# A change to a kernel

A Trainium2 kernel in raw Bass. Each change is traced through the code before it is run; then its result is given, and at the end why.

## The inputs

From the reference program:

~~~python
kernel_name = 'mk_recurrent_d2_jaxref_r8_415e50'
~~~

The reference program's inputs, by name, type and shape:

~~~text
L0_attn_x: float32 [8, 512, 128]
L0_attn_Wg: float32 [128, 128]
L0_attn_bg: float32 [128]
L0_attn_Wv: float32 [128, 128]
L0_attn_bv: float32 [128]
L0_attn_Wd: float32 [128, 128]
L0_attn_bd: float32 [128]
L0_ffn_macro_w: float32 [128, 4]
L0_ffn_micro_w: float32 [4, 128, 2]
L0_ffn_gate_w: float32 [8, 128, 256]
L0_ffn_up_w: float32 [8, 128, 256]
L0_ffn_down_w: float32 [8, 256, 128]
L1_attn_Wq: float32 [128, 128]
L1_attn_bq: float32 [128]
L1_attn_Wk: float32 [128, 128]
L1_attn_bk: float32 [128]
L1_attn_Wv: float32 [128, 128]
L1_attn_bv: float32 [128]
L1_attn_Wo: float32 [128, 128]
L1_attn_bo: float32 [128]
L1_ffn_gate_w: float32 [8, 128]
L1_ffn_w1: float32 [8, 128, 128]
L1_ffn_w2: float32 [8, 128, 128]
L1_ffn_w3: float32 [8, 128, 128]
L1_ffn_w1s: float32 [1, 128, 128]
L1_ffn_w2s: float32 [1, 128, 128]
L1_ffn_w3s: float32 [1, 128, 128]
~~~

## The kernel

This version passes the check below. Parts that the changes do not touch are left out, as marked.

~~~python
from contextlib import ExitStack
import concourse.bass as bass
from concourse import mybir
ALU = mybir.AluOpType
ACT = mybir.ActivationFunctionType
AX_X = mybir.AxisListType.X
F32 = mybir.dt.float32
I32 = mybir.dt.int32
U32 = mybir.dt.uint32
P = 128
SEQS = 8
TPS = 4
SEQ = TPS * P
TILES = SEQS * TPS
HALVES = 2
HT = TILES // HALVES
HSEQ = SEQS // HALVES
GROUPS = 4
EPG = 2
F0 = 256
FT = HT + GROUPS - 1
SORTED = HALVES * FT
ROW = P + EPG
HC = EPG * F0 // P
E1 = 8
PAIRS = E1 // 2
UNITS = PAIRS + 1
USEQ = UNITS * TPS
GU0 = EPG * F0
W0 = 2 * GU0 + HC * P
NR = GROUPS + GROUPS * EPG
RING = 3
BANKS = (0, 1, 7)
SCORE_BANKS = (6, 4, 5, 6)
EXP_AT = 15
DVE_TURNS = (14, 15)
LN_EPS = 1e-5
TOPK_EPS = 1e-9
ATT_EPS = 1e-6
MAGIC = float(1 << 23)
C_ID, C_LOWER, C_CAUSAL, C_ONES = (i * P for i in range(4))
C_FALL = C_CAUSAL + SEQ
C_TILE = C_FALL + E1
CONSTS = C_TILE + FT
def gated_recurrent_moe_two_layers(
    nc, x, consts, router0, attn0_w, attn0_b, experts0,
    attn1_w, attn1_b, wo1, bo1, w13, w2, out,
):
    ctx = ExitStack()
    with ctx:
        def sb(name, shape, dt=F32):
            return ctx.enter_context(nc.sbuf_tensor(name, shape, dt))
        def sem(name):
            return ctx.enter_context(nc.semaphore(name))
        sorted_rows = nc.dram_tensor("sorted_rows", [SORTED * P, ROW], F32, kind="Internal").ap()
        sorted_y = nc.dram_tensor("sorted_y", [SORTED * P, P], F32, kind="Internal").ap()
# ... lines 57 to 60 left out
        ps = ctx.enter_context(nc.psum_tensor("ps", [P, 8, 512], F32))
# ... lines 62 to 64 left out
        ones = cst[:, C_ONES:C_ONES + P]
        fall = cst[:, C_FALL:C_FALL + E1]
        r0 = sb("r0", [P, NR])
        a0w = sb("a0w", [P, 3 * P])
# ... lines 69 to 74 left out
        wo = sb("wo", [P, P])
        bo = sb("bo", [P, P])
        w13s = sb("w13s", [P, (2 * E1 + 2) * P])
        w2s = sb("w2s", [P, (E1 + 1) * P])
        vg_w = sb("vg_w", [P, P + E1])
        bv_wo = sb("bv_wo", [P, P])
        bv_cols = sb("bv_cols", [P, P])
        minus_half = sb("minus_half", [P, 2 * TPS])
        minus_one = sb("minus_one", [P, 1])
        zero_rows = sb("zero_rows", [P, 2 * ROW])
        warm = sb("warm", [P, 1])
        xa = sb("xa", [P, TILES, P])
        xnT = sb("xnT", [P, SEQS * SEQ])
        sorted_sb = sb("sorted_sb", [P, FT + TILES, ROW])
        rows = sorted_sb[:, FT:FT + TILES, :]
        slot = sb("slot", [P, TILES], U32)
        group = sb("group", [1, SORTED], I32)
        sT = sb("sT", [P, TILES, P])
        ya = xnT[:, :].rearrange("p (t d) -> p t d", d=P)
# ... lines 94 to 133 left out
        xn1 = sb("xn1", [P, TPS, P])
        xn1T = sb("xn1T", [P, SEQ])
        xc = sb("xc", [P, TPS, P])
        expq, linq = tg, tv
        qT = sb("qT", [P, SEQ])
        kT = sb("kT", [P, SEQ])
        vo = sb("vo", [P, TPS, P + 1])
        at = xnb[:, :, :].rearrange("p (s t) d -> p s (t d)", s=TPS)
        lg = sb("lg", [P, TPS, E1])
        e1 = sb("e1", [P, TPS, E1])
        pr = sb("pr", [P, TPS, E1])
        rq = sb("rq", [P, TPS, E1])
        oh1 = sb("oh1", [P, TPS, E1])
        oh2 = sb("oh2", [P, TPS, E1])
        rm = sb("rm", [P, TPS])
        rs = sb("rs", [P, TPS])
        score = sb("score", [P, TPS, E1])
        den = sb("den", [P, TPS])
        s1 = sb("s1", [P, TPS, P])
        sg1 = sb("sg1", [P, RING, 2 * P])
        h1 = sb("h1", [P, RING, 2 * P])
        h1T = sb("h1T", [P, 2, 2 * P])
        gf = sb("gf", [P, 2, P])
        of = sb("of", [P, 2, P])
        xo = sb("xo", [P, 2, P])
        names = """dummy_set warm x_in consts_in attn0_in attn1_in experts0_in experts1_in zeroed zero_tile pool_const
            chain vars rstds normed turned xnT_ready routed lgT_ready lg_turned scored rows_ready
            counted placed slots_ready group_ready bias0_ready bias1_ready
            rec_mm rec_act rec_x rec_scan rec_turned rec_out fused fused_out
            f_row f_turned f_w f_xT f_gate f_up f_sg f_h f_hT f_hTs f_down f_y gathered
            c_chain c_gy c_var c_rstd c_xn c_turned c_xT c_copy c_q c_k c_lin c_expq c_qkT
            c_v c_lg c_lgm c_exp c_scores c_a c_at c_num c_den c_s1
            m_gu m_sg m_h m_hT m_hTs m_y m_gf m_of m_xo""".split()
        s = {n: sem(n) for n in names}
        sorted_in = [sem(f"sorted_in{h}") for h in range(HALVES)]
        y_stored = [sem(f"y_stored{h}") for h in range(HALVES)]
        o_stored = [sem(f"o_stored{i}") for i in range(2)]
        def wait(eng, name, value):
            if not (isinstance(value, int) and value <= 0):
                eng.wait_ge(s[name] if isinstance(name, str) else name, value)
        FREE = 16
        scattered = [sem(f"scattered{h}") for h in range(HALVES)]
        def tile_of(tiles, n):
            return tiles[bass.ds(n, 1)].rearrange("o p c -> (o p) c")
        def seq_of(tiles, q):
            return tiles[:, bass.ds(q * TPS, TPS), :]
        def tile_at(tiles, n):
            return tiles[:, bass.ds(n, 1), :].rearrange("p o c -> p (o c)")
        def before_in_ring(j, u):
            if u >= RING:
                return USEQ * j + u - RING + 1
            if isinstance(j, int) and j == 0:
                return 0
            return USEQ * (j - 1) + max(v for v in range(USEQ) if v % RING == u) + 1
        block = ctx.enter_context(nc.Block())
        @block.sync
        def _(sp):
            for q in range(HSEQ):
                sp.dma_start(xa[:, TPS * q:TPS * (q + 1), :], x_t[q]).then_inc(s["x_in"], 16)
            sp.dma_start(cst[:, :], consts).then_inc(s["consts_in"], 16)
            sp.dma_start(r0[:, :], router0).then_inc(s["consts_in"], 16)
            sp.wait_ge(s["x_in"], 16 * HSEQ)
            for q in range(HSEQ, SEQS):
                sp.dma_start(xa[:, TPS * q:TPS * (q + 1), :], x_t[q]).then_inc(s["x_in"], 16)
            sp.dma_start(a0w[:, :], attn0_w).then_inc(s["attn0_in"], 16)
            sp.dma_start(a0b[:, :], attn0_b).then_inc(s["attn0_in"], 16)
            sp.wait_ge(s["zero_tile"], 1)
            sp.dma_start(sorted_rows.rearrange("(p n r) c -> p n (r c)", p=P, r=2),
                         zero_rows[:, :].unsqueeze(1).broadcast_to([P, SORTED // 2, 2 * ROW])).then_inc(s["zeroed"], 16)
            for to, src in ((a1w, attn1_w), (a1b, attn1_b), (wo, wo1), (bo, bo1)):
                sp.dma_start(to[:, :], src).then_inc(s["attn1_in"], 16)
            sp.dma_start(w0s[:, :], experts0).then_inc(s["experts0_in"], 16)
            sp.dma_start(vg_w[:, P:P + E1], w13[:, (2 * E1 + 2) * P:]).then_inc(s["experts1_in"], 16)
            sp.dma_start(w13s[:, :], w13[:, 0:(2 * E1 + 2) * P]).then_inc(s["experts1_in"], 16)
            sp.dma_start(w2s[:, :], w2).then_inc(s["experts1_in"], 16)
            for h in range(HALVES):
                sp.wait_ge(scattered[h], 16 * HT)
                n = slice(FT * h, FT * (h + 1))
                sp.dma_start(sorted_sb[:, n, :], rows_t[:, n, :]).then_inc(sorted_in[h], 16)
            for h in range(HALVES):
                sp.wait_ge(s["f_y"], FT * (h + 1))
                n = slice(FT * h, FT * (h + 1))
                sp.dma_start(y_t[:, n, :], sorted_sb[:, n, 0:P]).then_inc(y_stored[h], 16)
            with sp.Fori(0, SEQS) as b:
                for t in range(TPS):
                    sp.wait_ge(s["m_xo"], b * TPS + t + 1)
                    sp.dma_start(tile_of(out_t, b * TPS + t), xo[:, t % 2, :]).then_inc(o_stored[t % 2], 16)
            for par in range(2):
                sp.wait_ge(o_stored[par], FREE + 16 * TILES // 2)
            for h in range(HALVES):
                sp.wait_ge(y_stored[h], 16)
        @block.gpsimd
        def _(pool):
            pool.memset(minus_half[:, :], -0.5).then_inc(s["pool_const"], 1)
            pool.memset(zero_rows[:, :], 0.0).then_inc(s["zero_tile"], 1)
            pool.memset(vo[:, :, P:P + 1], 1.0).then_inc(s["pool_const"], 1)
            pool.memset(minus_one[:, :], -1.0).then_inc(s["pool_const"], 1)
            pool.wait_ge(s["pool_const"], 3)
            for i in range(2 * HALVES):
                pool.wait_ge(s["vars"], i + 1)
                if i >= 2:
                    pool.wait_ge(s["normed"], 2 * (i - 1))
                part = slice((i % 2) * 2 * TPS, (i % 2 + 1) * 2 * TPS)
                pool.tensor_tensor(rstd[:, part], var[:, part], minus_half[:, :], ALU.pow).then_inc(s["rstds"], 1)
            pool.wait_ge(s["zeroed"], 16)
            for h in range(HALVES):
                pool.wait_ge(s["slots_ready"], h + 1)
                pool.wait_ge(s["rows_ready"], HSEQ * (h + 1))
                for t in range(HT * h, HT * (h + 1)):
                    pool.indirect_dma_start(
                        sorted_rows, bass.IndirectOffsetOnAxis(ap=slot[:, t:t + 1], axis=0),
                        rows[:, t, :], None).then_inc(scattered[h], 16)
            def gather(b):
                if b % HSEQ == 0:
                    pool.wait_ge(y_stored[b // HSEQ], 16)
                if b > 0:
                    pool.wait_ge(s["gathered"], 16 * TPS * b)
                for t in range(TPS * b, TPS * (b + 1)):
                    pool.indirect_dma_start(
                        ya[:, t, :], None, sorted_y[0:FT * P * (b // HSEQ + 1)],
                        bass.IndirectOffsetOnAxis(ap=slot[:, t:t + 1], axis=0)).then_inc(s["gathered"], 16)
            def row_at_hand(n, par):
                wait(pool, "f_turned", n - 1)
                wait(pool, "f_w", n - 1)
                pool.tensor_copy(srow[:, par, :], tile_at(sorted_sb, n)).then_inc(s["f_row"], 1)
            def rows_at_hand(i):
                for par in range(2):
                    row_at_hand(2 * i + par, par)
            mid = FT // 2
            pool.wait_ge(sorted_in[0], 16)
            rows_at_hand(0)
            with pool.Fori(1, mid) as i:
                rows_at_hand(i)
            pool.wait_ge(sorted_in[1], 16)
            late = SORTED // 2 - HSEQ
            with pool.Fori(mid, late) as i:
                rows_at_hand(i)
            for b in range(HSEQ):
                rows_at_hand(late + b)
                gather(b)
            gather(HSEQ)
            for b in range(SEQS):
                pool.wait_ge(s["c_var"], b + 1)
                pool.tensor_tensor(rstd1[:, :], var1[:, :], minus_half[:, 0:TPS], ALU.pow).then_inc(s["c_rstd"], 1)
                if HSEQ + 1 + b < SEQS:
                    gather(HSEQ + 1 + b)
                pool.wait_ge(s["c_xT"], b + 1)
                for t in range(TPS):
                    if b > 0:
                        pool.wait_ge(s["m_gu"], USEQ * (b - 1) + UNITS * (t + 1))
                    pool.tensor_copy(xc[:, t, :], xn1T[:, t * P:(t + 1) * P]).then_inc(s["c_copy"], 1)
        @block.scalar
        def _(act):
            act.wait_ge(s["dummy_set"], 1)
            nc.scalar.activation(dummy[:, 1:2], dummy[:, 0:1], ACT.Silu).then_inc(s["warm"], 1)
            def xnT_out(h, j):
                act.wait_ge(s["turned"], HSEQ * h + j + 1)
                q = HSEQ * h + j
                nc.scalar.copy(xnT[:, q * SEQ:(q + 1) * SEQ], ps[:, j, :]).then_inc(s["xnT_ready"], 1)
            def lgT_out(h, j):
                act.wait_ge(s["routed"], HSEQ * h + j + 1)
                if HSEQ * h + j >= 2:
                    act.wait_ge(s["lg_turned"], HSEQ * h + j - 1)
                nc.scalar.copy(lgT[:, j % 2, :], ps[0:NR, 4 + j % 2, :]).then_inc(s["lgT_ready"], 1)
# ... lines 298 to 313 left out
            def rec_tanh(q, par):
                act.wait_ge(s["rec_mm"], q + 1)
                wait(act, "rec_scan", q - 1)
                nc.scalar.activation(tg[:, par, :], ps[:, 3 * par, :], ACT.Tanh, bias=a0bh[:, 0:1], scale=0.5)
                nc.scalar.activation(tv[:, par, :], ps[:, 3 * par + 1, :], ACT.Tanh, bias=a0b[:, 1:2])
                nc.scalar.activation(td[:, par, :], ps[:, 3 * par + 2, :], ACT.Tanh, bias=a0bh[:, 2:3],
                                     scale=0.5).then_inc(s["rec_act"], 1)
            def rec_out(q, par):
                act.wait_ge(s["rec_turned"], q + 1)
                nc.scalar.copy(seq_of(sT, q), ps[:, 6 + par, :].rearrange("p (t d) -> p t d", d=P)).then_inc(s["rec_out"], 1)
            def rec_pair(i):
                rec_tanh(2 * i, 0)
                if not (isinstance(i, int) and i == 0):
                    rec_out(2 * i - 1, 1)
                rec_tanh(2 * i + 1, 1)
                rec_out(2 * i, 0)
# ... lines 330 to 333 left out
            def sxT_out(n, par):
                act.wait_ge(s["f_turned"], n + 1)
                nc.scalar.copy(sxT[:, par, :], ps[:, 7, 0:P]).then_inc(s["f_xT"], 1)
            def gate_silu(n, par):
                act.wait_ge(s["f_gate"], n + 1)
                wait(act, "f_h", n - 1)
                nc.scalar.activation(sg0[:, par, :], ps[:, par, :], ACT.Silu).then_inc(s["f_sg"], 1)
            def h0T_out(n, par):
                act.wait_ge(s["f_hT"], n + 1)
                nc.scalar.copy(h0T[:, par, :], ps[:, 4 + par, :]).then_inc(s["f_hTs"], 1)
            def experts0_slot(n, par, before=1, after=1):
                gate_silu(n, par)
                if after:
                    sxT_out(n + 1, 1 - par)
                if before:
                    h0T_out(n - 1, 1 - par)
# ... lines 350 to 358 left out
            def front(k, u):
                if u == 0:
                    act.wait_ge(s["gathered"], 16 * TPS * (k + 1))
                    nc.scalar.activation(gy[:, :].rearrange("p (t d) -> p t d", d=P), seq_of(ya, k),
                                         ACT.Silu).then_inc(s["c_gy"], 1)
                if u == 8:
                    act.wait_ge(s["c_turned"], k + 1)
                    wait(act, "c_copy", TPS * k)
                    nc.scalar.copy(xn1T[:, :], ps[:, 4, :]).then_inc(s["c_xT"], 1)
                for at_u, i, name in ((10, 0, "c_q"), (11, 1, "c_k")):
                    if u == at_u:
                        act.wait_ge(s[name], k + 1)
                        nc.scalar.activation(linq[:, i, :], ps[:, 5 + i, :], ACT.Identity,
                                             bias=a1b1[:, i:i + 1]).then_inc(s["c_lin"], 1)
                if u == EXP_AT:
                    act.wait_ge(s["c_lin"], 2 * (k + 1))
                    for i in range(2):
                        nc.scalar.activation(expq[:, i, :], linq[:, i, :], ACT.Exp,
                                             bias=minus_one[:, 0:1]).then_inc(s["c_expq"], 1)
                    act.wait_ge(s["c_lgm"], k + 1)
                    nc.scalar.activation(e1[:, :, :], lg[:, :, :], ACT.Exp).then_inc(s["c_exp"], 1)
            def unit_silu(j, u):
                t, p = divmod(u, UNITS)
                n = USEQ * j + u
                if u == 0:
                    act.wait_ge(s["c_scores"], j + 1)
                act.wait_ge(s["m_gu"], n + 1)
                wait(act, "m_h", before_in_ring(j, u))
                bank = ps[:, BANKS[u % RING], :]
                if p < PAIRS:
                    for e in range(2):
                        last = nc.scalar.activation(sg1[:, u % RING, e * P:(e + 1) * P], bank[:, e * P:(e + 1) * P],
                                                    ACT.Silu, scale=score[:, t, 2 * p + e:2 * p + e + 1])
                else:
                    last = nc.scalar.activation(sg1[:, u % RING, 0:P], bank[:, 0:P], ACT.Silu)
                last.then_inc(s["m_sg"], 1)
            def unit_hT(j, u):
                n = USEQ * j + u
                w = 2 * P if u % UNITS < PAIRS else P
                act.wait_ge(s["m_hT"], n + 1)
                if u - 1 in DVE_TURNS:
                    act.wait_ge(s["m_hTs"], n)
                nc.scalar.copy(h1T[:, u % 2, 0:w], ps[:, 2, 0:w]).then_inc(s["m_hTs"], 1)
            def final_silu(j, t):
                act.wait_ge(s["m_y"], USEQ * j + UNITS * (t + 1))
                if t >= 2:
                    act.wait_ge(s["m_of"], TPS * j + t - 1)
                else:
                    wait(act, "m_of", TPS * j + t - 1)
                nc.scalar.activation(gf[:, t % 2, :], ps[:, 3, 0:P], ACT.Silu).then_inc(s["m_gf"], 1)
            def step(k, fronts=True, tiles=True, before=True):
                for u in range(USEQ):
                    if tiles:
                        unit_silu(k - 1, u)
                        if (before or u >= 2) and u - 2 not in DVE_TURNS:
                            unit_hT(k - 1, u - 2)
                        if (u - 2) % UNITS == 0 and (before or u > 2):
                            final_silu(k - 1, (u - 2) // UNITS - 1)
                    if fronts:
                        front(k, u)
            act.wait_ge(s["bias1_ready"], 1)
            act.wait_ge(s["pool_const"], 3)
            step(0, tiles=False)
            step(1, before=False)
            with act.Fori(2, SEQS) as k:
                step(k)
            step(SEQS, fronts=False)
            unit_hT(SEQS - 1, USEQ - 2)
            unit_hT(SEQS - 1, USEQ - 1)
            final_silu(SEQS - 1, TPS - 1)
        @block.tensor
        def _(pe):
            pe.wait_ge(s["consts_in"], 32)
            def turn_xn(h, j):
                pe.wait_ge(s["normed"], HSEQ * h + j + 1)
                for t in range(TPS):
                    last = pe.transpose(ps[:, j, t * P:(t + 1) * P], xnb[:, TPS * j + t, :], ident)
                last.then_inc(s["turned"], 1)
            def route(h, j):
                q = HSEQ * h + j
                pe.wait_ge(s["xnT_ready"], q + 1)
                if q >= 2:
                    pe.wait_ge(s["lgT_ready"], q - 1)
                pe.matmul(ps[0:NR, 4 + j % 2, :], r0[:, :], xnT[:, q * SEQ:(q + 1) * SEQ],
                          start=True, stop=True).then_inc(s["routed"], 1)
            def turn_logits(h, j):
                pe.wait_ge(s["lgT_ready"], HSEQ * h + j + 1)
                if h > 0 and j == 0:
                    pe.wait_ge(s["scored"], h)
                for t in range(TPS):
                    c = (TPS * j + t) * NR
                    last = pe.transpose(ps[:, 6, c:c + NR], lgT[:, j % 2, t * P:(t + 1) * P], ident[0:NR, 0:NR])
                last.then_inc(s["lg_turned"], 1)
            for h in range(HALVES):
                turn_xn(h, 0)
                turn_xn(h, 1)
                route(h, 0)
                route(h, 1)
                turn_xn(h, 2)
                turn_xn(h, 3)
                turn_logits(h, 0)
                turn_logits(h, 1)
                route(h, 2)
                route(h, 3)
                turn_logits(h, 2)
# ... lines 464 to 468 left out
            def rec_project(q, par):
                wait(pe, "rec_act", q - 1)
                for i in range(3):
                    last = pe.matmul(ps[:, 3 * par + i, :], a0w[:, i * P:(i + 1) * P],
                                     xnT[:, bass.ds(q * SEQ, SEQ)], start=True, stop=True)
                last.then_inc(s["rec_mm"], 1)
            def rec_turn(q, par):
                pe.wait_ge(s["rec_scan"], q + 1)
                for t in range(TPS):
                    last = pe.transpose(ps[:, 6 + par, t * P:(t + 1) * P], scan[:, par, t * P:(t + 1) * P], ident)
                last.then_inc(s["rec_turned"], 1)
            def rec_pair(i):
                rec_project(2 * i, 0)
                if not (isinstance(i, int) and i == 0):
                    rec_turn(2 * i - 1, 1)
                rec_project(2 * i + 1, 1)
                rec_turn(2 * i, 0)
# ... lines 486 to 498 left out
            def group_of(reg):
                return pe.snap(reg, min_val=0, max_val=(GROUPS - 1) * W0)
            def turn_rows(n, par):
                pe.wait_ge(s["f_row"], n + 1)
                pe.transpose(ps[:, 7, 0:P], srow[:, par, 0:P], ident).then_inc(s["f_turned"], 1)
            def gate(n, par):
                g = group_of(at_hand[par])
                pe.wait_ge(s["f_xT"], n + 1)
                pe.matmul(ps[:, par, :], sxT[:, par, :], w0s[:, bass.ds(g, GU0)],
                          start=True, stop=True).then_inc(s["f_gate"], 1)
            def up(n, par):
                g = group_of(at_hand[par])
                pe.matmul(ps[:, 2 + par, :], sxT[:, par, :], w0s[:, bass.ds(g + GU0, GU0)],
                          start=True, stop=True).then_inc(s["f_up"], 1)
            def turn_h0(n, par):
                pe.wait_ge(s["f_h"], n + 1)
                for c in range(HC):
                    last = pe.transpose(ps[:, 4 + par, c * P:(c + 1) * P], h0[:, par, c * P:(c + 1) * P], ident)
                last.then_inc(s["f_hT"], 1)
            def down(n, par):
                g = group_of(behind[par])
                pe.wait_ge(s["f_hTs"], n + 1)
                wait(pe, "f_y", n)
                for c in range(HC):
                    last = pe.matmul(ps[:, 6, 0:P], h0T[:, par, c * P:(c + 1) * P],
                                     w0s[:, bass.ds(g + 2 * GU0 + c * P, P)], start=(c == 0), stop=(c == HC - 1))
                last.then_inc(s["f_down"], 1)
            def experts0_slot(n, par, before=2, after=1):
                gate(n, par)
                if before > 1:
                    down(n - 2, par)
                pe.reg_mov(behind[par], at_hand[par])
                if after:
                    turn_rows(n + 1, 1 - par)
                up(n, par)
                if after:
                    pe.reg_load(at_hand[1 - par], group[0:1, bass.ds(n + 1, 1)])
                if before > 0:
                    turn_h0(n - 1, 1 - par)
# ... lines 538 to 552 left out
            def front(k, u):
                if u == 8:
                    pe.wait_ge(s["c_xn"], k + 1)
                    for t in range(TPS):
                        last = pe.transpose(ps[:, 4, t * P:(t + 1) * P], xn1[:, t, :], ident)
                    last.then_inc(s["c_turned"], 1)
                if u == 10:
                    pe.wait_ge(s["c_xT"], k + 1)
                    wait(pe, "c_s1", k)
                    pe.matmul(ps[:, 5, :], a1w[:, 0:P], xn1T[:, :], start=True, stop=True).then_inc(s["c_q"], 1)
                if u == 11:
                    pe.matmul(ps[:, 6, :], a1w[:, P:2 * P], xn1T[:, :], start=True, stop=True).then_inc(s["c_k"], 1)
                for at_u, bank, pair in ((12, 4, 0), (13, 5, 1)):
                    if u == at_u:
                        if pair:
                            pe.wait_ge(s["c_lin"], 2 * k + 1)
                        for t in (2 * pair, 2 * pair + 1):
                            o = (t % 2) * (P + E1)
                            last = pe.matmul(ps[:, bank, o:o + P + E1], xn1T[:, t * P:(t + 1) * P], vg_w[:, :],
                                             start=True, stop=True)
                        last.then_inc(s["c_v"], 1)
            def scores(k, sr):
                if sr == 0:
                    pe.wait_ge(s["c_qkT"], 2 * (k + 1))
                    pe.wait_ge(s["c_lg"], 2 * (k + 1))
                if sr == 3:
                    pe.wait_ge(s["c_at"], TPS * k + 1)
                pe.matmul(ps[:, SCORE_BANKS[sr], 0:SEQ - sr * P], kT[:, sr * P:(sr + 1) * P], qT[:, sr * P:SEQ],
                          start=True, stop=True).then_inc(s["c_a"], 1)
            def attend(j):
                pe.wait_ge(s["c_at"], TPS * (j + 1))
                for c in range(TPS):
                    o = (c % 2) * (P + 1)
                    for sr in range(c + 1):
                        last = pe.matmul(ps[:, 5 + c // 2, o:o + P + 1], at[:, sr, c * P:(c + 1) * P], vo[:, sr, :],
                                         start=(sr == 0), stop=(sr == c))
                last.then_inc(s["c_num"], 1)
            def unit_gu(j, u):
                t, p = divmod(u, UNITS)
                w = 4 * P if p < PAIRS else 2 * P
                if p == 0:
                    pe.wait_ge(s["c_copy"], TPS * j + t + 1)
                wait(pe, "m_h", before_in_ring(j, u))
                pe.matmul(ps[:, BANKS[u % RING], 0:w], xc[:, t, :], w13s[:, 4 * P * p:4 * P * p + w],
                          start=True, stop=True).then_inc(s["m_gu"], 1)
            def unit_turn(j, u):
                n = USEQ * j + u
                pe.wait_ge(s["m_h"], n + 1)
                wait(pe, "m_hTs", n)
                for e in range(2 if u % UNITS < PAIRS else 1):
                    last = pe.transpose(ps[:, 2, e * P:(e + 1) * P], h1[:, u % USEQ % RING, e * P:(e + 1) * P], ident)
                last.then_inc(s["m_hT"], 1)
            def unit_down(j, u):
                t, p = divmod(u, UNITS)
                n = USEQ * j + u
                pe.wait_ge(s["m_hTs"], n + 1)
                if p == 0:
                    pe.wait_ge(s["m_gf"], FREE + TPS * j + t)
                for e in range(2 if p < PAIRS else 1):
                    last = pe.matmul(ps[:, 3, 0:P], h1T[:, u % 2, e * P:(e + 1) * P],
                                     w2s[:, (2 * p + e) * P:(2 * p + e + 1) * P],
                                     start=(p == 0 and e == 0), stop=(p == PAIRS))
                last.then_inc(s["m_y"], 1)
            def step(k, fronts=True, tiles=True, before=True):
                for u in range(USEQ):
                    if tiles:
                        unit_gu(k - 1, u)
                        if before or u >= 2:
                            unit_turn(k - 1, u - 2)
                        if 1 <= u <= TPS:
                            scores(k - 1, u - 1)
                        if before or u >= 3:
                            unit_down(k - 1, u - 3)
                        if u == TPS + 2:
                            attend(k - 1)
                    if fronts:
                        front(k, u)
# ... lines 630 to 640 left out
        def _(dve):
            chain = [0]
            def link(ins):
                chain[0] += 1
                ins.then_inc(s["chain"], 1)
                dve.wait_ge(s["chain"], chain[0])
            nc.vector.memset(dummy[:, :], 0.0).then_inc(s["dummy_set"], 1)
# ... lines 648 to 650 left out
            def stats(h):
                dve.wait_ge(s["x_in"], 16 * HSEQ * (h + 1))
                for i in range(2):
# ... lines 654 to 660 left out
                    nc.vector.tensor_scalar(var[:, r.start:r.stop], mv[:, r.start:r.stop, 1], LN_EPS, None,
                                            ALU.add).then_inc(s["vars"], 1)
            def normalise(h):
                if h > 0:
                    dve.wait_ge(s["turned"], HSEQ * h)
                    dve.wait_ge(s["rows_ready"], HSEQ * h)
                for j in range(HSEQ):
                    if j % 2 == 0:
                        dve.wait_ge(s["rstds"], 2 * h + j // 2 + 1)
                    for t in range(TPS * j, TPS * (j + 1)):
                        last = nc.vector.tensor_scalar(xnb[:, t, :], xa[:, HT * h + t, :], mv[:, t, 0:1], rstd[:, t:t + 1],
                                                       ALU.subtract, ALU.mult)
                    last.then_inc(s["normed"], 1)
# ... lines 674 to 730 left out
            dve.wait_ge(s["attn0_in"], 32)
            nc.vector.tensor_scalar(a0bh[:, :], a0b[:, :], 0.5, None, ALU.mult).then_inc(s["bias0_ready"], 1)
            dve.wait_ge(s["attn1_in"], 16 * 4)
            nc.vector.tensor_scalar(a1b1[:, :], a1b[:, 0:2], 1.0, None, ALU.add)
            nc.vector.tensor_scalar(bv_cols[:, :], ones, a1b[:, 2:3], None, ALU.mult).then_inc(s["bias1_ready"], 1)
            slots(1)
            def rec_scan(q, par):
                dve.wait_ge(s["rec_act"], q + 1)
                nc.vector.tensor_scalar(td[:, par, :], td[:, par, :], 0.499, 0.5, ALU.mult, ALU.add).then_inc(s["rec_x"], 1)
                nc.vector.scalar_tensor_tensor(tg[:, par, :], tg[:, par, :], 1.0, tv[:, par, :],
                                               ALU.add, ALU.mult).then_inc(s["rec_x"], 1)
                dve.wait_ge(s["rec_x"], 2 * q + 2)
                wait(dve, "rec_turned", q - 1)
                nc.vector.tensor_tensor_scan(scan[:, par, :], td[:, par, :], tg[:, par, :], 0.0,
                                             ALU.mult, ALU.add).then_inc(s["rec_scan"], 1)
            def rec_pair(i):
                rec_scan(2 * i, 0)
                rec_scan(2 * i + 1, 1)
# ... lines 749 to 754 left out
            def weights(n, par):
                dve.wait_ge(s["f_row"], n + 1)
                wait(dve, "f_h", n - 1)
                nc.vector.tensor_copy(sw[:, par, :], srow[:, par, P:ROW]).then_inc(s["f_w"], 1)
            def hidden(n, par):
                dve.wait_ge(s["f_sg"], n + 1)
                wait(dve, "f_hT", n - 1)
                dve.wait_ge(s["f_w"], n + 1)
                dve.wait_ge(s["f_up"], n + 1)
                for e in range(EPG):
                    c = slice(e * F0, (e + 1) * F0)
                    last = nc.vector.scalar_tensor_tensor(h0[:, par, c], sg0[:, par, c], sw[:, par, e:e + 1],
                                                          ps[:, 2 + par, c], ALU.mult, ALU.mult)
                last.then_inc(s["f_h"], 1)
            def result(n):
                dve.wait_ge(s["f_down"], n + 1)
                nc.vector.tensor_copy(tile_at(sorted_sb, n)[:, 0:P], ps[:, 6, 0:P]).then_inc(s["f_y"], 1)
            def experts0_slot(n, par, before=2, after=1):
                if after:
                    weights(n + 1, 1 - par)
                if before > 1:
                    result(n - 2)
                hidden(n, par)
            weights(0, 0)
            experts0_slot(0, 0, before=0)
            experts0_slot(1, 1, before=1)
            with dve.Fori(1, SORTED // 2 - 1) as i:
                experts0_slot(2 * i, 0)
                experts0_slot(2 * i + 1, 1)
            experts0_slot(SORTED - 2, 0)
            experts0_slot(SORTED - 1, 1, after=0)
            result(SORTED - 2)
            result(SORTED - 1)
            R_AT = (1, 1, 1, 1, 0, 0, 0, 0, 0, 0, 0, 0, 0, 0, 1, 0, 0, 4, 4, 8)
            R_STEPS = sum(R_AT)
            def front(k, u):
                n = [R_STEPS * k + sum(R_AT[:u])]
                def then(ins):
                    n[0] = n[0] + 1
                    ins.then_inc(s["c_chain"], 1)
                    dve.wait_ge(s["c_chain"], n[0])
                by_expert = [P, TPS, E1]
                g3 = gy[:, :].rearrange("p (t d) -> p t d", d=P)
                if u == 0:
                    dve.wait_ge(s["c_gy"], k + 1)
                    then(nc.vector.tensor_tensor(g3, g3, seq_of(sT, k), ALU.mult))
                if u == 1:
                    then(nc.vector.scalar_tensor_tensor(seq_of(xa, k), g3, 0.5, seq_of(xa, k), ALU.mult, ALU.add))
                if u == 2:
                    for t in range(TPS):
                        last = nc.vector.bn_stats(st1[:, t, :], xa[:, bass.ds(k * TPS + t, 1), :].rearrange("p o d -> p (o d)"))
                    then(last)
                if u == 3:
                    for t in range(TPS):
                        last = nc.vector.bn_aggr(mv1[:, t, :], st1[:, t, :])
                    then(last)
                    nc.vector.tensor_scalar(var1[:, :], mv1[:, :, 1], LN_EPS, None, ALU.add).then_inc(s["c_var"], 1)
                if u == 5:
                    dve.wait_ge(s["c_rstd"], k + 1)
                    for t in range(TPS):
                        last = nc.vector.tensor_scalar(xn1[:, t, :], xa[:, bass.ds(k * TPS + t, 1), :].rearrange("p o d -> p (o d)"),
                                                       mv1[:, t, 0:1], rstd1[:, t:t + 1], ALU.subtract, ALU.mult)
                    last.then_inc(s["c_xn"], 1)
                for at_u, bank, pair in ((12, 4, 0), (13, 5, 1)):
                    if u == at_u:
                        dve.wait_ge(s["c_v"], 2 * k + pair + 1)
                        two = ps[:, bank, 0:2 * (P + E1)].rearrange("p (t c) -> p t c", c=P + E1)
                        nc.vector.tensor_tensor(vo[:, 2 * pair:2 * pair + 2, 0:P], two[:, :, 0:P],
                                                bv_wo[:, :].unsqueeze(1).broadcast_to([P, 2, P]), ALU.add)
                        nc.vector.tensor_copy(lg[:, 2 * pair:2 * pair + 2, :], two[:, :, P:P + E1]).then_inc(s["c_lg"], 1)
                if u == 14:
                    dve.wait_ge(s["c_lg"], 2 * (k + 1))
                    then(nc.vector.tensor_reduce(rm[:, :], lg[:, :, :], AX_X, ALU.max))
                    nc.vector.tensor_tensor(lg[:, :, :], lg[:, :, :], rm[:, :].unsqueeze(2).broadcast_to(by_expert),
                                            ALU.subtract).then_inc(s["c_lgm"], 1)
                for i, at_u in enumerate((16, 17)):
                    if u == at_u:
                        dve.wait_ge(s["c_expq"], 2 * k + i + 1)
                        nc.vector.scalar_tensor_tensor((qT, kT)[i][:, :], expq[:, i, :], 1.0, linq[:, i, :],
                                                       ALU.min, ALU.max).then_inc(s["c_qkT"], 1)
                if u == 17:
                    dve.wait_ge(s["c_exp"], k + 1)
                    then(nc.vector.tensor_reduce(rs[:, :], e1[:, :, :], AX_X, ALU.add))
                    then(nc.vector.reciprocal(rs[:, :], rs[:, :]))
                    then(nc.vector.tensor_tensor(pr[:, :, :], e1[:, :, :], rs[:, :].unsqueeze(2).broadcast_to(by_expert), ALU.mult))
                    then(nc.vector.tensor_reduce(rm[:, :], pr[:, :, :], AX_X, ALU.max))
                for at_u, src, oh in ((18, pr, oh1), (19, rq, oh2)):
                    if u == at_u:
                        if oh is oh2:
                            then(nc.vector.scalar_tensor_tensor(rq[:, :, :], oh1[:, :, :], -2.0, pr[:, :, :], ALU.mult, ALU.add))
                            then(nc.vector.tensor_reduce(rm[:, :], rq[:, :, :], AX_X, ALU.max))
                        then(nc.vector.tensor_tensor(oh[:, :, :], src[:, :, :], rm[:, :].unsqueeze(2).broadcast_to(by_expert), ALU.is_ge))
                        then(nc.vector.tensor_tensor(oh[:, :, :], oh[:, :, :], fall.unsqueeze(1).broadcast_to(by_expert), ALU.mult))
                        then(nc.vector.tensor_reduce(rs[:, :], oh[:, :, :], AX_X, ALU.max))
                        then(nc.vector.tensor_tensor(oh[:, :, :], oh[:, :, :], rs[:, :].unsqueeze(2).broadcast_to(by_expert), ALU.is_equal))
                if u == 19:
                    then(nc.vector.tensor_tensor(oh1[:, :, :], oh1[:, :, :], oh2[:, :, :], ALU.add))
                    then(nc.vector.tensor_tensor(pr[:, :, :], pr[:, :, :], oh1[:, :, :], ALU.mult))
                assert not isinstance(k, int) or n[0] == R_STEPS * k + sum(R_AT[:u + 1]), (u, n)
            def scores_out(k):
                nc.vector.tensor_copy(score[:, :, :], pr[:, :, :]).then_inc(s["c_scores"], 1)
            def masked(k, sr):
                dve.wait_ge(s["c_a"], TPS * k + sr + 1)
                w = SEQ - sr * P
                nc.vector.tensor_tensor(at[:, sr, sr * P:SEQ], ps[:, SCORE_BANKS[sr], 0:w], cst[:, C_CAUSAL:C_CAUSAL + w],
                                        ALU.mult).then_inc(s["c_at"], 1)
            def attention(j):
                dve.wait_ge(s["c_num"], j + 1)
                for i in range(2):
                    nc.vector.tensor_scalar(den[:, 2 * i:2 * i + 2],
                                            ps[:, 5 + i, 0:2 * (P + 1)].rearrange("p (t c) -> p t c", c=P + 1)[:, :, P],
                                            ATT_EPS, None, ALU.add).then_inc(s["c_den"], 1)
                dve.wait_ge(s["c_den"], 3 * j + 2)
                nc.vector.reciprocal(den[:, :], den[:, :]).then_inc(s["c_den"], 1)
                dve.wait_ge(s["c_den"], 3 * j + 3)
                for c in range(TPS):
                    o = (c % 2) * (P + 1)
                    last = nc.vector.scalar_tensor_tensor(s1[:, c, :], ps[:, 5 + c // 2, o:o + P], den[:, c:c + 1], bo[:, :],
                                                          ALU.mult, ALU.add)
                last.then_inc(s["c_s1"], 1)
            def unit(j, u):
                t, p = divmod(u, UNITS)
                n = USEQ * j + u
                w = 2 * P if p < PAIRS else P
                bank = ps[:, BANKS[u % RING], :]
                dve.wait_ge(s["m_sg"], n + 1)
                wait(dve, "m_hT", before_in_ring(j, u))
                for e in range(w // P):
                    c = slice(e * P, (e + 1) * P)
                    last = nc.vector.scalar_tensor_tensor(
                        h1[:, u % RING, c], sg1[:, u % RING, c], score[:, t, 2 * p + e:2 * p + e + 1] if p < PAIRS else 1.0,
                        bank[:, w + e * P:w + (e + 1) * P], ALU.mult, ALU.mult)
                last.then_inc(s["m_h"], 1)
            def unit_hT(j, u):
                n = USEQ * j + u
                w = 2 * P if u % UNITS < PAIRS else P
                dve.wait_ge(s["m_hT"], n + 1)
                nc.vector.tensor_copy(h1T[:, u % 2, 0:w], ps[:, 2, 0:w]).then_inc(s["m_hTs"], 1)
            def final(j, t):
                par = t % 2
                m = TPS * j + t
                dve.wait_ge(s["m_gf"], FREE + m + 1)
                if t == 0:
                    dve.wait_ge(s["c_s1"], j + 1)
                nc.vector.tensor_tensor(of[:, par, :], gf[:, par, :], s1[:, t % TPS, :], ALU.mult).then_inc(s["m_of"], 1)
                dve.wait_ge(s["m_of"], m + 1)
                dve.wait_ge(o_stored[par], FREE + 16 * (2 * j + t // 2))
                nc.vector.tensor_tensor(xo[:, par, :], of[:, par, :], tile_at(xa, m), ALU.add).then_inc(s["m_xo"], 1)
            def step(k, fronts=True, tiles=True, before=True):
                for u in range(USEQ):
                    if tiles:
                        if u == EXP_AT + 1:
                            for v in DVE_TURNS:
                                unit_hT(k - 1, v)
                        unit(k - 1, u)
                        if 1 <= u <= TPS:
                            masked(k - 1, u - 1)
                        if u == TPS + 3:
                            attention(k - 1)
                        if (u - 2) % UNITS == 0 and (before or u > 2):
                            final(k - 1, (u - 2) // UNITS - 1)
                    if fronts:
                        front(k, u)
                if fronts:
                    scores_out(k)
            step(0, tiles=False)
            step(1, before=False)
            with dve.Fori(2, SEQS) as k:
                step(k)
            step(SEQS, fronts=False)
            final(SEQS - 1, TPS - 1)
def kernel(**inputs):
    import numpy as np
    import concourse.bacc as bacc
    from concourse import mybir as mb
    from concourse.bass_utils import run_bass_kernel_spmd
    f = {k: np.asarray(v) for k, v in inputs.items()}
    cat = np.concatenate
# ... lines 933 to 936 left out
    consts[:, C_ONES:C_FALL] = 1.0
    consts[:, C_FALL:C_FALL + E1] = np.arange(E1, 0, -1)
    consts[:, C_TILE:C_TILE + FT] = np.arange(FT)
    def columns(*names):
        return np.stack([f[n] for n in names], axis=1)
    ge = lambda w: w.reshape(GROUPS, EPG, P, F0).transpose(2, 0, 1, 3).reshape(P, GROUPS, EPG * F0)
    down = f["L0_ffn_down_w"].reshape(GROUPS, HC, P, P).transpose(2, 0, 1, 3).reshape(P, GROUPS, -1)
# ... lines 944 to 949 left out
    arrays = {
# ... lines 951 to 959 left out
        "bo1": np.tile(f["L1_attn_bo"], (P, 1)),
# ... lines 961 to 965 left out
    for name, a in arrays.items():
        a = np.ascontiguousarray(a)
        named[f"in_{name}"] = a
        args.append(nc.dram_tensor(f"in_{name}", a.shape, mb.dt.from_np(a.dtype), kind="ExternalInput").ap())
    args.append(nc.dram_tensor("out_x", arrays["x"].shape, mb.dt.from_np(arrays["x"].dtype), kind="ExternalOutput").ap())
# ... lines 971 to 974 left out
~~~

## The check

Each version is built for the chip and then run in the instruction-level simulator with its race detector on. The run must end, and the outputs must be finite and agree with the reference within bounds. A version can fail by a data race, a semaphore race, a deadlock, NaN or inf, wrong values, a read of memory that it has not written, or a refusal by the build. The simulator fills memory that was never written with NaN and refuses most reads of bytes that still belong to an earlier tile. The race detector takes semaphore waits and drains, with what follows from them, as order. Queue order serves between TensorE's matmuls and transposes, except in the row-tile case below; on another engine it does not order a compute instruction's write after an earlier compute instruction's read, whatever the distance. It also counts as data races, when nothing orders them, two engines on one PSUM bank and 32-partition quadrant, reads included; two matmuls from different row tiles of one tiling mode into one bank and quadrant; and two Pool instructions in which different Q7 cores both read or both write the same 16 partitions, the cores being counted from each operand's start partition. A wait on an engine's compute instruction covers its earlier compute instructions. Most reads of SBUF or PSUM bytes last written under another tensor's name are refused, padding included.

## Change 1, to the kernel above

~~~diff
--- before.py
+++ after.py
@@ -1,3 +1,4 @@
+import math
 from contextlib import ExitStack
 import concourse.bass as bass
 from concourse import mybir
@@ -81,6 +82,7 @@
         bv_cols = sb("bv_cols", [P, P])
         minus_half = sb("minus_half", [P, 2 * TPS])
         minus_one = sb("minus_one", [P, 1])
+        base_e = sb("base_e", [P, TPS])
         zero_rows = sb("zero_rows", [P, 2 * ROW])
         warm = sb("warm", [P, 1])
         xa = sb("xa", [P, TILES, P])
@@ -145,6 +147,8 @@
         rq = sb("rq", [P, TPS, E1])
         oh1 = sb("oh1", [P, TPS, E1])
         oh2 = sb("oh2", [P, TPS, E1])
+        r4 = sb("r4", [P, TPS, 4])
+        r2 = sb("r2", [P, TPS, 2])
         rm = sb("rm", [P, TPS])
         rs = sb("rs", [P, TPS])
         score = sb("score", [P, TPS, E1])
@@ -162,7 +166,7 @@
             rec_mm rec_act rec_x rec_scan rec_turned rec_out fused fused_out
             f_row f_turned f_w f_xT f_gate f_up f_sg f_h f_hT f_hTs f_down f_y gathered
             c_chain c_gy c_var c_rstd c_xn c_turned c_xT c_copy c_q c_k c_lin c_expq c_qkT
-            c_v c_lg c_lgm c_exp c_scores c_a c_at c_num c_den c_s1
+            c_v c_lg r_chain c_scores c_a c_at c_num c_den c_s1
             m_gu m_sg m_h m_hT m_hTs m_y m_gf m_of m_xo""".split()
         s = {n: sem(n) for n in names}
         sorted_in = [sem(f"sorted_in{h}") for h in range(HALVES)]
@@ -228,7 +232,8 @@
             pool.memset(zero_rows[:, :], 0.0).then_inc(s["zero_tile"], 1)
             pool.memset(vo[:, :, P:P + 1], 1.0).then_inc(s["pool_const"], 1)
             pool.memset(minus_one[:, :], -1.0).then_inc(s["pool_const"], 1)
-            pool.wait_ge(s["pool_const"], 3)
+            pool.memset(base_e[:, :], math.e).then_inc(s["pool_const"], 1)
+            pool.wait_ge(s["pool_const"], 4)
             for i in range(2 * HALVES):
                 pool.wait_ge(s["vars"], i + 1)
                 if i >= 2:
@@ -272,16 +277,51 @@
                 rows_at_hand(late + b)
                 gather(b)
             gather(HSEQ)
+            links = [0]
+            def link(ins):
+                links[0] += 1
+                ins.then_inc(s["r_chain"], 1)
+                pool.wait_ge(s["r_chain"], links[0])
+            by_expert = [P, TPS, E1]
+            def widened(a):
+                return a[:, :].unsqueeze(2).broadcast_to(by_expert)
+            def over_experts(to, a, op):
+                link(pool.tensor_tensor(r4[:, :, :], a[:, :, 0:4], a[:, :, 4:8], op))
+                link(pool.tensor_tensor(r2[:, :, :], r4[:, :, 0:2], r4[:, :, 2:4], op))
+                link(pool.tensor_tensor(to[:, :], r2[:, :, 0], r2[:, :, 1], op))
+            def route(b):
+                pool.wait_ge(s["c_lg"], 2 * (b + 1))
+                over_experts(rm, lg, ALU.max)
+                link(pool.tensor_tensor(e1[:, :, :], lg[:, :, :], widened(rm), ALU.subtract))
+                link(pool.tensor_tensor(e1[:, :, :], base_e[:, :].unsqueeze(2).broadcast_to(by_expert), e1[:, :, :], ALU.pow))
+                over_experts(rs, e1, ALU.add)
+                link(pool.tensor_tensor(pr[:, :, :], e1[:, :, :], widened(rs), ALU.divide))
+                for src, oh in ((pr, oh1), (rq, oh2)):
+                    if oh is oh2:
+                        link(pool.tensor_tensor(rq[:, :, :], pr[:, :, :], oh1[:, :, :], ALU.subtract))
+                    over_experts(rm, src, ALU.max)
+                    link(pool.tensor_tensor(oh[:, :, :], src[:, :, :], widened(rm), ALU.is_ge))
+                    link(pool.tensor_tensor(oh[:, :, :], oh[:, :, :], fall.unsqueeze(1).broadcast_to(by_expert), ALU.mult))
+                    over_experts(rs, oh, ALU.max)
+                    link(pool.tensor_tensor(oh[:, :, :], oh[:, :, :], widened(rs), ALU.is_equal))
+                link(pool.tensor_tensor(oh1[:, :, :], oh1[:, :, :], oh2[:, :, :], ALU.add))
+            def copy_tile(b, t):
+                if b > 0:
+                    pool.wait_ge(s["m_gu"], USEQ * (b - 1) + UNITS * (t + 1))
+                pool.tensor_copy(xc[:, t, :], xn1T[:, t * P:(t + 1) * P]).then_inc(s["c_copy"], 1)
             for b in range(SEQS):
                 pool.wait_ge(s["c_var"], b + 1)
                 pool.tensor_tensor(rstd1[:, :], var1[:, :], minus_half[:, 0:TPS], ALU.pow).then_inc(s["c_rstd"], 1)
                 if HSEQ + 1 + b < SEQS:
                     gather(HSEQ + 1 + b)
                 pool.wait_ge(s["c_xT"], b + 1)
-                for t in range(TPS):
-                    if b > 0:
-                        pool.wait_ge(s["m_gu"], USEQ * (b - 1) + UNITS * (t + 1))
-                    pool.tensor_copy(xc[:, t, :], xn1T[:, t * P:(t + 1) * P]).then_inc(s["c_copy"], 1)
+                for t in range(TPS - 1):
+                    copy_tile(b, t)
+                route(b)
+                copy_tile(b, TPS - 1)
+                if b > 0:
+                    pool.wait_ge(s["m_h"], USEQ * b)
+                pool.tensor_tensor(score[:, :, :], pr[:, :, :], oh1[:, :, :], ALU.mult).then_inc(s["c_scores"], 1)
         @block.scalar
         def _(act):
             act.wait_ge(s["dummy_set"], 1)
@@ -372,11 +412,7 @@
                                              bias=a1b1[:, i:i + 1]).then_inc(s["c_lin"], 1)
                 if u == EXP_AT:
                     act.wait_ge(s["c_lin"], 2 * (k + 1))
-                    for i in range(2):
-                        nc.scalar.activation(expq[:, i, :], linq[:, i, :], ACT.Exp,
-                                             bias=minus_one[:, 0:1]).then_inc(s["c_expq"], 1)
-                    act.wait_ge(s["c_lgm"], k + 1)
-                    nc.scalar.activation(e1[:, :, :], lg[:, :, :], ACT.Exp).then_inc(s["c_exp"], 1)
+                    nc.scalar.activation(expq[:, :, :], linq[:, :, :], ACT.Exp, bias=minus_one[:, 0:1]).then_inc(s["c_expq"], 1)
             def unit_silu(j, u):
                 t, p = divmod(u, UNITS)
                 n = USEQ * j + u
@@ -417,7 +453,7 @@
                     if fronts:
                         front(k, u)
             act.wait_ge(s["bias1_ready"], 1)
-            act.wait_ge(s["pool_const"], 3)
+            act.wait_ge(s["pool_const"], 4)
             step(0, tiles=False)
             step(1, before=False)
             with act.Fori(2, SEQS) as k:
@@ -562,7 +598,7 @@
                     pe.matmul(ps[:, 5, :], a1w[:, 0:P], xn1T[:, :], start=True, stop=True).then_inc(s["c_q"], 1)
                 if u == 11:
                     pe.matmul(ps[:, 6, :], a1w[:, P:2 * P], xn1T[:, :], start=True, stop=True).then_inc(s["c_k"], 1)
-                for at_u, bank, pair in ((12, 4, 0), (13, 5, 1)):
+                for at_u, bank, pair in ((EXP_AT + 1, 4, 0), (EXP_AT + 2, 5, 1)):
                     if u == at_u:
                         if pair:
                             pe.wait_ge(s["c_lin"], 2 * k + 1)
@@ -785,7 +821,7 @@
             experts0_slot(SORTED - 1, 1, after=0)
             result(SORTED - 2)
             result(SORTED - 1)
-            R_AT = (1, 1, 1, 1, 0, 0, 0, 0, 0, 0, 0, 0, 0, 0, 1, 0, 0, 4, 4, 8)
+            R_AT = (1, 1, 1, 1) + (0,) * (USEQ - 4)
             R_STEPS = sum(R_AT)
             def front(k, u):
                 n = [R_STEPS * k + sum(R_AT[:u])]
@@ -793,7 +829,6 @@
                     n[0] = n[0] + 1
                     ins.then_inc(s["c_chain"], 1)
                     dve.wait_ge(s["c_chain"], n[0])
-                by_expert = [P, TPS, E1]
                 g3 = gy[:, :].rearrange("p (t d) -> p t d", d=P)
                 if u == 0:
                     dve.wait_ge(s["c_gy"], k + 1)
@@ -815,44 +850,19 @@
                         last = nc.vector.tensor_scalar(xn1[:, t, :], xa[:, bass.ds(k * TPS + t, 1), :].rearrange("p o d -> p (o d)"),
                                                        mv1[:, t, 0:1], rstd1[:, t:t + 1], ALU.subtract, ALU.mult)
                     last.then_inc(s["c_xn"], 1)
-                for at_u, bank, pair in ((12, 4, 0), (13, 5, 1)):
+                for at_u, bank, pair in ((EXP_AT + 1, 4, 0), (EXP_AT + 2, 5, 1)):
                     if u == at_u:
                         dve.wait_ge(s["c_v"], 2 * k + pair + 1)
                         two = ps[:, bank, 0:2 * (P + E1)].rearrange("p (t c) -> p t c", c=P + E1)
                         nc.vector.tensor_tensor(vo[:, 2 * pair:2 * pair + 2, 0:P], two[:, :, 0:P],
                                                 bv_wo[:, :].unsqueeze(1).broadcast_to([P, 2, P]), ALU.add)
                         nc.vector.tensor_copy(lg[:, 2 * pair:2 * pair + 2, :], two[:, :, P:P + E1]).then_inc(s["c_lg"], 1)
-                if u == 14:
-                    dve.wait_ge(s["c_lg"], 2 * (k + 1))
-                    then(nc.vector.tensor_reduce(rm[:, :], lg[:, :, :], AX_X, ALU.max))
-                    nc.vector.tensor_tensor(lg[:, :, :], lg[:, :, :], rm[:, :].unsqueeze(2).broadcast_to(by_expert),
-                                            ALU.subtract).then_inc(s["c_lgm"], 1)
-                for i, at_u in enumerate((16, 17)):
+                for i, at_u in enumerate((EXP_AT + 3, EXP_AT + 4)):
                     if u == at_u:
-                        dve.wait_ge(s["c_expq"], 2 * k + i + 1)
+                        dve.wait_ge(s["c_expq"], k + 1)
                         nc.vector.scalar_tensor_tensor((qT, kT)[i][:, :], expq[:, i, :], 1.0, linq[:, i, :],
                                                        ALU.min, ALU.max).then_inc(s["c_qkT"], 1)
-                if u == 17:
-                    dve.wait_ge(s["c_exp"], k + 1)
-                    then(nc.vector.tensor_reduce(rs[:, :], e1[:, :, :], AX_X, ALU.add))
-                    then(nc.vector.reciprocal(rs[:, :], rs[:, :]))
-                    then(nc.vector.tensor_tensor(pr[:, :, :], e1[:, :, :], rs[:, :].unsqueeze(2).broadcast_to(by_expert), ALU.mult))
-                    then(nc.vector.tensor_reduce(rm[:, :], pr[:, :, :], AX_X, ALU.max))
-                for at_u, src, oh in ((18, pr, oh1), (19, rq, oh2)):
-                    if u == at_u:
-                        if oh is oh2:
-                            then(nc.vector.scalar_tensor_tensor(rq[:, :, :], oh1[:, :, :], -2.0, pr[:, :, :], ALU.mult, ALU.add))
-                            then(nc.vector.tensor_reduce(rm[:, :], rq[:, :, :], AX_X, ALU.max))
-                        then(nc.vector.tensor_tensor(oh[:, :, :], src[:, :, :], rm[:, :].unsqueeze(2).broadcast_to(by_expert), ALU.is_ge))
-                        then(nc.vector.tensor_tensor(oh[:, :, :], oh[:, :, :], fall.unsqueeze(1).broadcast_to(by_expert), ALU.mult))
-                        then(nc.vector.tensor_reduce(rs[:, :], oh[:, :, :], AX_X, ALU.max))
-                        then(nc.vector.tensor_tensor(oh[:, :, :], oh[:, :, :], rs[:, :].unsqueeze(2).broadcast_to(by_expert), ALU.is_equal))
-                if u == 19:
-                    then(nc.vector.tensor_tensor(oh1[:, :, :], oh1[:, :, :], oh2[:, :, :], ALU.add))
-                    then(nc.vector.tensor_tensor(pr[:, :, :], pr[:, :, :], oh1[:, :, :], ALU.mult))
                 assert not isinstance(k, int) or n[0] == R_STEPS * k + sum(R_AT[:u + 1]), (u, n)
-            def scores_out(k):
-                nc.vector.tensor_copy(score[:, :, :], pr[:, :, :]).then_inc(s["c_scores"], 1)
             def masked(k, sr):
                 dve.wait_ge(s["c_a"], TPS * k + sr + 1)
                 w = SEQ - sr * P
@@ -915,8 +925,6 @@
                             final(k - 1, (u - 2) // UNITS - 1)
                     if fronts:
                         front(k, u)
-                if fronts:
-                    scores_out(k)
             step(0, tiles=False)
             step(1, before=False)
             with dve.Fori(2, SEQS) as k:
~~~

### Trace

**Step 1. The diff in order.**
- `base_e` [128,4], `r4` [128,4,4] and `r2` [128,4,2] are new in SBUF.
- `c_lgm` and `c_exp` go, and `r_chain` comes.
- Pool adds a `base_e` memset, and its `pool_const` wait becomes 4.
- Pool gains `link`, `over_experts`, `route` and `copy_tile`. It runs top-2 routing on `lg, e1, pr, rq, oh1, oh2, rm, rs`, and writes `score` with `c_scores`.
- ScalarE makes one `expq` activation over both halves (`c_expq` +1), and its logits exp is gone. Its `pool_const` wait is 4.
- TensorE's v/logits matmuls (banks 4 and 5) move from u = 12, 13 to 16, 17.
- VectorE's `R_AT` shrinks to four ones. Its v/lg evacuation moves to 16, 17 and `qT`/`kT` to 18, 19. Its routing and `scores_out` are removed.

**Step 2. Constants and memory.** `pool_const` receives exactly 4 increments, all from Pool, and Pool waits for 4 before using `minus_half` or `base_e`. The new tiles take 16 + 64 + 32 = 112 payload bytes per partition. Growth is small and the total cannot be formed from the printed lines. All are SBUF, so the rule that GpSimd cannot touch PSUM is kept: `route` reads `lg`, not `ps`. `fall` lies in `cst`. TensorE waits `consts_in` 32, then raises `c_v`, VectorE raises `c_lg` after it, and Pool waits `c_lg`, so the table has landed before Pool reads it.

**Step 3. Shapes and operations.** `over_experts` folds 8→4→2→1, and `to[:, :]` and `r2[:, :, 0]` are both [128,4]. `widened` gives [128,4,8]. The ops are max, subtract, pow, add, divide, is_ge, mult and is_equal. `pow` as a Pool `tensor_tensor` already stands in the `rstd1` line; for divide and the compares on Pool the Trainium skill does not say, which leaves a small residual. All operands start at partition 0, so each Q7 core works on its own 16 partitions and no cross-core pair arises.

**Step 4. Values.** e1 = e^(lg − max) and pr = e1/sum, as before up to rounding. Does `rq = pr - oh1` still mask the winner, where -2 was used? The winner becomes pr − 1 ≤ 0 and the others stay positive, so a tie at 0 needs all others underflowed. Ordinary logits do not give that. Tie-breaking by `fall` is the same sequence. score = pr·(oh1+oh2), as before.

**Step 5. The Pool chain.** Per route the links are 3+1+1+3+1 = 9, then 9 for oh1, 10 for oh2 and 1 for the sum: 29. For b = 0 the waits run 1..29, for b = 4 117..145, for b = 7 204..232. Every link is waited at its own value, so reuse of `r4`, `r2`, `rm`, `rs` and the in-place `e1` is ordered. The last instruction, the `score` product, is not linked. Can route(b+1) write `pr` while it is still read? ScalarE waits `c_scores` b+1 at u = 0 of step b+1 and then raises `m_sg`. VectorE waits that `m_sg` before front u = 3 raises `c_var` b+2, which Pool waits before route(b+1). That orders the write.

**Step 6. `lg` between VectorE and Pool.** VectorE rewrites `lg` at u = 16 of step k. Pool's reads for k−1 lie before its `rstd1` op for k, whose `c_rstd` k+1 VectorE waits at u = 5. The read side waits `c_lg` 2(b+1), with both halves written. Sound both ways.

**Step 7. `score`.** For b > 0 Pool waits `m_h` ≥ 20b, which means all twenty units of j = b−1. Each `m_h` follows VectorE's own `score` read and its `m_sg` wait, so ScalarE's reads are covered too. For b = 0 there is no earlier reader. Readers for j = b wait `c_scores` b+1 on ScalarE, and VectorE inherits it through `m_sg`.

**Step 8. `xc` and `xn1T`.** `c_copy` still rises four times per b. ScalarE's rewrite of `xn1T` waits `c_copy` 4k, so it follows the delayed fourth copy of k−1. TensorE's later reads at 16, 17 precede its next `c_turned`, which ScalarE waits. Tile 3's write waits `m_gu` 20b, after all reads of the old tile.

**Step 9. Moved PSUM work.** At u = 16 TensorE writes bank 4, having waited `c_xT` k+1 at u = 10. Bank 5 at u = 17 waits `c_lin` 2k+1, after the q evacuation. In step k+1 `scores(k,0)` waits `c_lg` 2(k+1) and `c_qkT` 2(k+1), covering VectorE's reads of banks 4 and 5 and ScalarE's of bank 6. The `vo` rewrite at u = 16 follows `c_num` at u = 7. No bank is shared without a wait.

**Step 10. `linq`, `expq`, `qT`.** Their VectorE reads now lie at 18, 19. ScalarE's next `linq` write waits `c_q` k+2, raised after TensorE waited `c_qkT` 2(k+1) at u = 1 of step k+1; the next `expq` write comes later still. `c_expq` is now one per k and both waits ask k+1. `qT` and `kT` are rewritten after VectorE waited every `c_a` of k−1 in `masked`.

**Step 11. Waits that left with removed blocks.** ScalarE lost its `c_lgm` wait. Does `gy` at u = 0 still follow VectorE's read at u = 1 of the previous step? `c_turned` of that step follows `c_xn`, so yes. VectorE lost its later chain waits. `mv1` is rewritten after the `c_xn` op's read because VectorE waited `c_v`, which TensorE raised after `c_xn`. `R_AT` has 20 entries and one `then` at each of u = 0..3, so the assertion holds.

**Step 12. Deadlock, a middle step k = 4.** TensorE u = 16 does gu 16, turn 14, down 13, then v pair 0. VectorE at u = 16 turns 14 and 15, and 15 needs TensorE's u = 17 turn, which needs `m_hTs` 15 (relative) from VectorE's turn of 14. TensorE's front at 16 needs nothing from VectorE's u = 16, so both advance, and `c_v` then arrives. Pool copies three tiles (`m_gu` up to 60+15), then needs `c_lg` 10 from this step; no one in step 4 needs copy 20 or `c_scores` 5. Step 5 does: ScalarE at u = 0 and u = 8, and TensorE at gu 15. Pool's `m_h` 80 comes from step 4's u = 19. Step 0 has no tiles, and step 8 needs only Pool's b = 7, which waits `m_h` 140. Later gathers are issued in iteration b for step b+5. No cycle.

**Step 13. Weighing.** The riskiest new access is Pool's direct write of `score`, closed by `pool.wait_ge(s["m_h"], USEQ * b)`. Next is the rewrite of `lg`, closed by the `c_rstd` wait. What remains is legality of the divide and compares on Pool, and the unseen space total. The forecast is a pass.

Verdict before the run: it passes the check (chance of passing: 86 in 100).

### Result

The version was refused by the build.

~~~text
AssertionError: tensor_tensor on nc.gpsimd: max with in0 dt.float32, in1 dt.float32 and out dt.float32 has no Pool-engine datapath: with a floating-point out the Pool engine runs only pow, or add, subtract and mult on floating-point inputs (neuron-cc: NCC_IBIR766 "the Pool engine only supports pow/add/subtract/mult for float TensorTensor", or NCC_IXCG966 / NCC_IXCG083 when in0 is a 32- or 64-bit integer); use nc.vector.tensor_tensor
  line 229, in gated_recurrent_moe_two_layers: @block.gpsimd
  line 320, in _: route(b)
  line 294, in route: over_experts(rm, lg, ALU.max)
  line 289, in over_experts: link(pool.tensor_tensor(r4[:, :, :], a[:, :, 0:4], a[:, :, 4:8], op))
~~~

## Trying a fix

The message refuses `max` in a Pool `tensor_tensor` with float32 operands; for a floating-point output Pool has only pow, add, subtract and mult. The first link in `over_experts(rm, lg, ALU.max)` sets it off. Step 3 listed these operations and left divide and the compares open, but took max as legal. The same slip stands in the later max folds, `ALU.divide`, `ALU.is_ge` and `ALU.is_equal`. The repair tried here gives max and the compares to VectorE while Pool keeps the softmax arithmetic and the direct `score` product. The divide can stay on Pool: `rs` to the power -0.5, squared, then a product. The handoffs need counts: `c_chain` 17b+5 once the logits maximum stands, `r_chain` 8(k+1) once `pr` stands, and `c_chain` 17(b+1) before Pool reads the summed `oh1`.

~~~diff
--- before.py
+++ after.py
@@ -177,4 +177,7 @@
                 eng.wait_ge(s[name] if isinstance(name, str) else name, value)
         FREE = 16
+        R_AT = (1, 1, 1, 1) + (0,) * (USEQ - 7) + (1, 0, 12)
+        R_STEPS = sum(R_AT)
+        ROUTE_LINKS = 8
         scattered = [sem(f"scattered{h}") for h in range(HALVES)]
         def tile_of(tiles, n):
@@ -292,18 +295,12 @@
             def route(b):
                 pool.wait_ge(s["c_lg"], 2 * (b + 1))
-                over_experts(rm, lg, ALU.max)
+                pool.wait_ge(s["c_chain"], R_STEPS * b + sum(R_AT[:EXP_AT + 3]))
                 link(pool.tensor_tensor(e1[:, :, :], lg[:, :, :], widened(rm), ALU.subtract))
                 link(pool.tensor_tensor(e1[:, :, :], base_e[:, :].unsqueeze(2).broadcast_to(by_expert), e1[:, :, :], ALU.pow))
                 over_experts(rs, e1, ALU.add)
-                link(pool.tensor_tensor(pr[:, :, :], e1[:, :, :], widened(rs), ALU.divide))
-                for src, oh in ((pr, oh1), (rq, oh2)):
-                    if oh is oh2:
-                        link(pool.tensor_tensor(rq[:, :, :], pr[:, :, :], oh1[:, :, :], ALU.subtract))
-                    over_experts(rm, src, ALU.max)
-                    link(pool.tensor_tensor(oh[:, :, :], src[:, :, :], widened(rm), ALU.is_ge))
-                    link(pool.tensor_tensor(oh[:, :, :], oh[:, :, :], fall.unsqueeze(1).broadcast_to(by_expert), ALU.mult))
-                    over_experts(rs, oh, ALU.max)
-                    link(pool.tensor_tensor(oh[:, :, :], oh[:, :, :], widened(rs), ALU.is_equal))
-                link(pool.tensor_tensor(oh1[:, :, :], oh1[:, :, :], oh2[:, :, :], ALU.add))
+                link(pool.tensor_tensor(rs[:, :], rs[:, :], minus_half[:, 0:TPS], ALU.pow))
+                link(pool.tensor_tensor(rs[:, :], rs[:, :], rs[:, :], ALU.mult))
+                link(pool.tensor_tensor(pr[:, :, :], e1[:, :, :], widened(rs), ALU.mult))
+                assert links[0] == ROUTE_LINKS * (b + 1)
             def copy_tile(b, t):
                 if b > 0:
@@ -320,4 +317,5 @@
                 route(b)
                 copy_tile(b, TPS - 1)
+                pool.wait_ge(s["c_chain"], R_STEPS * (b + 1))
                 if b > 0:
                     pool.wait_ge(s["m_h"], USEQ * b)
@@ -822,6 +820,4 @@
             result(SORTED - 2)
             result(SORTED - 1)
-            R_AT = (1, 1, 1, 1) + (0,) * (USEQ - 4)
-            R_STEPS = sum(R_AT)
             def front(k, u):
                 n = [R_STEPS * k + sum(R_AT[:u])]
@@ -830,4 +826,5 @@
                     ins.then_inc(s["c_chain"], 1)
                     dve.wait_ge(s["c_chain"], n[0])
+                by_expert = [P, TPS, E1]
                 g3 = gy[:, :].rearrange("p (t d) -> p t d", d=P)
                 if u == 0:
@@ -863,4 +860,18 @@
                         nc.vector.scalar_tensor_tensor((qT, kT)[i][:, :], expq[:, i, :], 1.0, linq[:, i, :],
                                                        ALU.min, ALU.max).then_inc(s["c_qkT"], 1)
+                if u == EXP_AT + 2:
+                    dve.wait_ge(s["c_lg"], 2 * (k + 1))
+                    then(nc.vector.tensor_reduce(rm[:, :], lg[:, :, :], AX_X, ALU.max))
+                if u == EXP_AT + 4:
+                    dve.wait_ge(s["r_chain"], ROUTE_LINKS * (k + 1))
+                    for src, oh in ((pr, oh1), (rq, oh2)):
+                        if oh is oh2:
+                            then(nc.vector.scalar_tensor_tensor(rq[:, :, :], oh1[:, :, :], -2.0, pr[:, :, :], ALU.mult, ALU.add))
+                        then(nc.vector.tensor_reduce(rm[:, :], src[:, :, :], AX_X, ALU.max))
+                        then(nc.vector.tensor_tensor(oh[:, :, :], src[:, :, :], rm[:, :].unsqueeze(2).broadcast_to(by_expert), ALU.is_ge))
+                        then(nc.vector.tensor_tensor(oh[:, :, :], oh[:, :, :], fall.unsqueeze(1).broadcast_to(by_expert), ALU.mult))
+                        then(nc.vector.tensor_reduce(rs[:, :], oh[:, :, :], AX_X, ALU.max))
+                        then(nc.vector.tensor_tensor(oh[:, :, :], oh[:, :, :], rs[:, :].unsqueeze(2).broadcast_to(by_expert), ALU.is_equal))
+                    then(nc.vector.tensor_tensor(oh1[:, :, :], oh1[:, :, :], oh2[:, :, :], ALU.add))
                 assert not isinstance(k, int) or n[0] == R_STEPS * k + sum(R_AT[:u + 1]), (u, n)
             def masked(k, sr):
~~~

Pool is left with subtract, pow, add and mult, all of which the message allows. VectorE's new steps number 1 at u = 17 and 12 at u = 19, so `R_STEPS` is 17; Pool links 8 per route. The new risk is a cycle: VectorE at u = 19 waits for Pool, whose three copies need only gate-up unit 14 of that step, so none closes. Reuse of `rm`, `rs`, `pr` and `oh1` follows those waits and `m_sg`. No space is added. A fault hidden behind the build error remains possible. Chance of passing: 85 in 100.

The patched version passed the check.

The run confirms that the build accepts what is left on Pool, and that the two-way handoff ends with no race, no deadlock and values within bounds; the patched version was not run on a chip. The patch cures the fault. It gives up part of the change: VectorE takes back 13 routing instructions per step, and at u = 19 it waits for Pool's `pr`. No run tested the square-root form of the divide alone.

## Why change 1 failed

The deciding rule comes from the build's message: which operations a Pool `tensor_tensor` may run depends on the dtype of its output, and the float list is short. The GPSIMD page of the Trainium skill sets elementwise add/mul/max against Pool on speed, which is looser than the message for max.

Of the 29 linked instructions in one `route`, 15 are max, one is divide, two are `is_ge` and two are `is_equal`: 20 outside the list. Before the change the maxima and the compares stood on `nc.vector`, and in place of the divide stood a reciprocal and a product there.

The trace in hindsight. Step 3 went wrong. It found a precedent for `pow` alone and left "divide and the compares" as a small residual. It never questioned max, the operation that was refused first. Shapes and partitions were checked with care, but the pair of engine and operation was not.

The printed code gave a warning: before the change, the only ALU operation in any printed Pool `tensor_tensor` was `ALU.pow`, while every max, compare and product in the routing stood on `nc.vector`. That alone does not prove a ban, but it left seven operations new to this engine without support. Step 13 named the risk for the divide and the compares, again without max, and ranked the `score` write above it.

The recount in step 5 (29 links, waits up to 232) holds against the code, but no program with those links was built. The waits of steps 7 and 9, on `m_h` before the `score` product and around the moved PSUM work, stand unchanged in the patched version, which passed.

To carry over. When elementwise work moves to Pool, check each ALU operation together with its dtypes before any ordering: with a floating-point output the builder accepts only `pow`, or add, subtract and mult on floating-point inputs, in a Pool `tensor_tensor`. Operations that a helper receives as an argument, such as `op` in `over_experts`, need the same check.
